# Normalized self-attention and block-quantized gated feed-forward over sixteen sequences

A Trainium2 kernel in raw Bass, and a series of changes to it. Each change is traced through the code, then its result is given.

The kernel runs as three blocks: `first_block` prepares the first two sequences, `attention_block` walks the 16 batches, and `ffn_block` walks 64 row tiles. In attention each batch has four quads of four heads, and each quad has four steps. The tensor queue makes scores in PSUM, the scalar queue takes their exponentials and copies the weighted values out, and the gpsimd queue adds the two halves of those values before they are turned. Row maxima go through DRAM and return as `max_stack`, while the feed-forward block software-pipelines statistics, normalization, quantization, gating and the down projection over buffers of two. Within a block, order between engines is kept by explicit semaphore counts, most of them computed from the batch, quad, step or tile index.

## The inputs

The reference program's inputs, by name, type and shape:

~~~text
L0_attn_x: float32 [16, 512, 256]
L0_attn_w_att_val: float32 [16, 16, 16]
L0_attn_wv_w: float32 [256, 256]
L0_attn_wv_b: float32 [256]
L0_attn_out_w: float32 [256, 256]
L0_attn_out_b: float32 [256]
L0_ffn_w_gate: float32 [704, 256]
L0_ffn_w_up: float32 [704, 256]
L0_ffn_w_down: float32 [256, 704]
~~~

## The kernel

This version passes the check below. Parts that the changes do not touch are left out, as marked.

~~~python
import concourse.bass as bass
from concourse import mybir
from contextlib import ExitStack
F32 = mybir.dt.float32
F32R = mybir.dt.float32r
ALU = mybir.AluOpType
ACT = mybir.ActivationFunctionType
AX = mybir.AxisListType
P = 128
B, T, E = 16, 512, 256
H, D = 16, 16
I = 704
TT = T // P
TILES = B * TT
HALVES = E // P
HH = H // HALVES
QUAD = 4
QUADS = H // QUAD
PAIRS = 2
ROWS = 2
BLK = 16
VW = 32
KM = 4 * D
STORES = (4 + 2) * 16
SLABS = 2 * I // P * HALVES + HALVES * ((I + P - 1) // P)
UNIT = 3
UNITS = B - 2
FK = [(k * P, min(P, I - k * P)) for k in range((I + P - 1) // P)]
CH = I // 2
SHIFT_MIN = 2.0 ** 22 + 2
TIE_DOWN = 1.0 - 2.0 ** -22
SCALE_MIN = 1e-12
EPS = 1e-5
def spread(ap, n):
    return ap.unsqueeze(2).broadcast_to([ap.shape[0], ap.shape[1], n])
# ... lines 36 to 41 left out
def wait(eng, semaphore, count):
    if not (isinstance(count, int) and count <= 0):
        eng.wait_ge(semaphore, count)
# ... lines 45 to 52 left out
def build(nc, x, w_att, wv_w, wv_b, out_w, out_b, w_gate, w_up, w_down, out):
    def dram(name, shape, dt):
        return nc.dram_tensor(name, shape, dt, kind="Internal").ap()
# ... lines 56 to 61 left out
    with whole:
        def sb(name, shape, dt=F32, ctx=whole):
            return ctx.enter_context(nc.sbuf_tensor(name, shape, dt))
# ... lines 65 to 76 left out
        sems = {n: whole.enter_context(nc.semaphore(n)) for n in
# ... lines 78 to 116 left out
def first_block(nc, ctx, x, w_att, wv_w, wv_b, out_w, out_b,
                xn, splits, v_dense, stats, mean_var, rstd, minus_half, eps, ident, x_all, out_T, out_bias,
                x_rows, q_rows, sems, qw_cols, vw_T, v_bias, q_stack, x_stack):
    def sb(name, shape, dt=F32):
        return ctx.enter_context(nc.sbuf_tensor(name, shape, dt))
    def pb(name, shape):
        return ctx.enter_context(nc.psum_tensor(name, shape, F32))
    def sem(name):
        return ctx.enter_context(nc.semaphore(name))
# ... lines 126 to 147 left out
    TURNS = [([vw_dh[:, n, a * P:(a + 1) * P] for a in range(HALVES) for n in range(HALVES)],
# ... lines 149 to 151 left out
    with nc.Block() as block:
        @block.sync
        def _(sp):
            def load_x(at, n, loaded):
                sp.dma_start(x_all[:, at * TT:(at + n) * TT, :],
                             x[at:at + n].rearrange("b (s p) e -> p (b s) e", p=P)).then_inc(loaded, 16)
            def store(a, dst, rows):
                for k, t in enumerate(rows):
                    sp.dma_start(dst[0:1, a, k].rearrange("o d h t -> (o d h) t"), t[:, a, :].bitcast(F32))\
                      .then_inc(stored[a], 16)
            load_x(0, 1, x_first)
            sp.dma_start(vw[:, :, :], wv_w.rearrange("(n p) e -> p n e", p=P)).then_inc(vw_loaded, 16)
            sp.dma_start(v_bias[:, :], wv_b.partition_broadcast(P)).then_inc(bias_loaded, 16)
            load_x(1, 1, x_second)
            sp.dma_start(ow[:, :, :], out_w.rearrange("(n p) e -> p n e", p=P)).then_inc(ow_loaded, 16)
            sp.dma_start(out_bias[:, :], out_b.partition_broadcast(P)).then_inc(bias_loaded, 16)
            for a in range(HALVES):
                sp.wait_ge(xl_done, a + 1)
                store(a, x_rows, (xh, xl, xl, xh))
            for a in range(HALVES):
                sp.wait_ge(ql_done, a + 1)
                store(a, q_rows, (qh, ql))
            sp.wait_ge(bias_loaded, 32)
            for g in range(2):
                load_stacks(sp, 0, g, x_stack, q_stack, x_rows, q_rows, stored, stack_loaded)
        @block.gpsimd
        def _(pool):
            pool.memset(ident[:, :], 0.0).then_inc(ident_zero, 1)
            pool.memset(qw[:, :, :], 0.0).then_inc(qw_zero, 1)
            pool.wait_ge(ident_zero, 1)
            pool.affine_select(out=ident[:, :], in_=ident[:, :], compare_op=ALU.not_equal, fill=1.0,
                               base=0, pattern=[[-1, P]], channel_multiplier=1).then_inc(ident_made, 1)
            pool.memset(minus_half[:, :], -0.5).then_inc(consts, 1)
            pool.memset(eps[:, :], EPS).then_inc(consts, 1)
            pool.wait_ge(vw_loaded, 16)
            for n in range(HALVES):
                pool.tensor_copy(vw_dh[:, n, :].rearrange("p (a d h) -> p a d h", d=D, h=HH),
                                 vw[:, n, :].rearrange("p (a h d) -> p a d h", d=D, h=HH)).then_inc(vw_ordered, 1)
            pool.wait_ge(consts, 2)
            for d in range(2):
                pool.wait_ge(mv_done, TT * (d + 1))
                wait(pool, xn_done, TT * d)
                pool.tensor_tensor(rstd[:, :], mean_var[:, :, 1], eps[:, :], ALU.add).then_inc(rstd_base, 1)
                pool.wait_ge(rstd_base, d + 1)
                pool.tensor_tensor(rstd[:, :], rstd[:, :], minus_half[:, :], ALU.pow).then_inc(rstd_done, 1)
        @block.scalar
        def _(act):
            def move(n):
                src, dst, _ = TURNS[n]
                act.wait_ge(turned, n + 1)
                rows = dst.shape[0]
                bank = turn_bank[n % 2][0:rows, 0:len(src), :]
                if len(dst.shape) == 2:
                    bank = bank.rearrange("p n t -> p (n t)")
                elif dst.shape[1] != len(src):
                    bank = bank.rearrange("p (a n) t -> p a (n t)", a=dst.shape[1])
                act.activation(dst, bank, ACT.Copy).then_inc(moved, 1)
            act.wait_ge(qw_zero, 1)
            for k in range(HH):
                act.dma_start(qw[k:P:HH, :, k * D:(k + 1) * D], w_att[k:H:HH].rearrange("a d e -> d a e"))\
                   .then_inc(qw_loaded, 16)
            move(0)
            for a in range(HALVES):
                act.wait_ge(x_turned, a + 1)
                act.activation(raw[:, a, :], x_bank[a][:, :], ACT.Copy).then_inc(x_copied, 1)
                act.activation(xh[:, a, :], x_bank[a][:, :], ACT.Copy).then_inc(xh_done, 1)
            for a in range(HALVES):
                act.wait_ge(q_made, a + 1)
                act.activation(qh[:, a, :], q_bank[a][:, :], ACT.Copy, scale=D ** -0.5).then_inc(qh_done, 1)
            move(1)
        @block.tensor
# ... lines 223 to 249 left out
        def _(dve):
            def statistics(d):
                wait(dve, mv_done, TT * d)
                for s in range(TT):
                    dve.bn_stats(stats[:, s, :], x_all[:, d * TT + s:d * TT + s + 1, :]).then_inc(bn_done, 1)
            def aggregate(d):
                dve.wait_ge(bn_done, TT * (d + 1))
                wait(dve, xn_done, TT * d)
                for s in range(TT):
                    dve.bn_aggr(mean_var[:, s, :], stats[:, s, :]).then_inc(mv_done, 1)
            def normalize(d):
                dve.wait_ge(rstd_done, d + 1)
# ... lines 262 to 293 left out
            for a in range(2):
                dve.wait_ge(v_made, a + 1)
                dve.tensor_tensor(v_dense[:, 2 * a:2 * a + 2, :], v_bank[a][:, :, :],
                                  v_bias[:, :].unsqueeze(1).broadcast_to([P, 2, E]), ALU.add).then_inc(v_done, 1)
def attention_block(nc, ctx, x, max_rows, w_gate, w_up, w_down, slabs, slabs_kept,
                    xn, splits, v_dense, stats, mean_var, rstd, minus_half, eps, ident,
                    x_all, out_T, out_bias, x_rows, q_rows, sems,
                    qw_cols, vw_T, v_bias, q_stack, x_stack):
    def sb(name, shape, dt=F32):
        return ctx.enter_context(nc.sbuf_tensor(name, shape, dt))
    def pb(name, shape):
        return ctx.enter_context(nc.psum_tensor(name, shape, F32))
    def sem(name):
        return ctx.enter_context(nc.semaphore(name))
# ... lines 308 to 331 left out
        sems[n] for n in ("bn_done", "mv_done", "rstd_base", "rstd_done", "xn_done", "xh_done",
                          "qh_done"))
    stored = [sems[f"stored{a}"] for a in range(HALVES)]
    x_loaded, ffn_loaded = sem("x_loaded"), sem("ffn_loaded")
    STACK = ROWS * 3 * 16
    pool_set, v_spread = sem("pool_set"), sem("v_spread")
    x_low, q_low, x_centred = sem("x_low"), sem("q_low"), sem("x_centred")
    bias_added, max_stored = sem("bias_added"), sem("max_stored")
    m_ready, m_used, m_split, m_low, m_turned = (
        sem(n) for n in ("m_ready", "m_used", "m_split", "m_low", "m_turned"))
    s_ready, p_ready, pv_done, pv_begun, pv_ended, pv_summed = (
        sem(n) for n in ("s_ready", "p_ready", "pv_done", "pv_begun", "pv_ended", "pv_summed"))
    misc_ready, kept_used, sum_used, recip_done = (
        sem(n) for n in ("misc_ready", "kept_used", "sum_used", "recip_done"))
    w_copied, w_loaded, w_stored = sem("w_copied"), sem("w_loaded"), sem("w_stored")
    w_peak, w_scaled, w_inverted, w_tied, w_in_units, w_magnified, w_shifted, w_unshifted, w_quantized = (
        sem(n) for n in ("w_peak", "w_scaled", "w_inverted", "w_tied", "w_in_units", "w_magnified",
                         "w_shifted", "w_unshifted", "w_quantized"))
    LAST = B * QUADS - 1
    IN_STEP = {(0, 1): ("x0", "rows3"), (0, 3): ("q0", "x1", "turn0"), (1, 1): ("weights", "rows0"), (1, 3): ("v0", "turn1"),
               (2, 1): ("q1", "rows1"), (2, 3): ("proj0",), (3, 1): ("v1",), (3, 3): ("proj1", "rows2")}
    ALL = [kind for kinds in IN_STEP.values() for kind in kinds]
    PREPARE = ("x0", "q0", "x1", "q1", "v0", "v1")
    FINISH = ("rows3", "turn0", "turn1", "proj0", "proj1")
    BY_ACT = [kind for kind in ALL if kind[0] in "xqw" or kind[:4] == "turn"]
    BY_DVE = [kind for kind in ALL if kind not in BY_ACT]
    IDLE_AFTER = (0, 2)
    TILES_IN_RING = []
    for g in range(QUADS):
        for j in range(TT):
            TILES_IN_RING += [("max", g, QUAD * j + k) for k in range(QUAD)]
            if j % 2 == 0:
                TILES_IN_RING.append(("pv", g, j // 2))
                if (g, j) == IDLE_AFTER:
                    TILES_IN_RING.append(None)
            else:
                TILES_IN_RING += IN_STEP[g, j]
    assert len(TILES_IN_RING) % len(ring) == 0
    AT = {tile: n for n, tile in enumerate(TILES_IN_RING) if tile}
    def bank(tile):
        return ring[AT[tile] % len(ring)]
    def stands(kind, b):
# ... lines 374 to 377 left out
        return {0: kind not in FINISH and kind != "weights", B - 1: kind not in PREPARE and kind != "weights",
                B: kind in FINISH}.get(b, True)
    def use(kind, b, kinds=ALL):
        order = [k for k in kinds if stands(k, b)]
        if isinstance(b, int):
# ... lines 383 to 408 left out
    def room(tiles, b):
        counts, sample = {}, {}
        for tile in tiles:
            n, c, probe = AT[tile], b, b if isinstance(b, int) else 2
            while True:
# ... lines 414 to 418 left out
                if in_ring(TILES_IN_RING[n], c):
                    semaphore, count = emptied(TILES_IN_RING[n], c)
                    size = emptied(TILES_IN_RING[n], probe)[1]
                    if semaphore not in counts or size > sample[semaphore]:
                        counts[semaphore], sample[semaphore] = count, size
                    break
        return list(counts.items())
    def prepared(c):
        return not isinstance(c, int) or c < B
    def quantizing(b):
        return not isinstance(b, int) or b < UNITS
    STATS = {(0, 2): (0, 1), (0, 3): (2, 3)}
    AGGREGATE = (1, 2)
    WEIGHTS = {(1, 3): "peak", (2, 0): "scale", (2, 1): "invert", (3, 0): "shift", (3, 1): "unshift"}
    POOL_STEP = {(0, 0): ("maxima", "values0", "halves", "x0"), (0, 1): ("values1",), (0, 3): ("values2", "values3"),
                 (1, 0): ("maxima", "q0"), (1, 1): ("halves", "x1"), (1, 3): ("deviation",), (2, 0): ("maxima", "normal0"),
                 (2, 1): ("halves", "normal1"), (2, 2): ("tie", "units"), (2, 3): ("q1", "normal2"),
                 (3, 0): ("maxima",), (3, 1): ("halves", "normal3"), (3, 2): ("quantized",)}
    ZEROED = 2
    POOL_SET = ZEROED + 3 + ROWS + 2 * QUADS
    COPIES = 12
    def head_of(place):
        return 2 * (place % ROWS) + place // ROWS
    with nc.Block() as block:
        @block.gpsimd
        def _(pool):
            def fill(n, at, value):
                wait(pool, pool_set, n)
                pool.memset(at, value).then_inc(pool_set, 1)
                return n + 1
            def set_up():
# ... lines 450 to 462 left out
            def deviation(d):
                pool.wait_ge(mv_done, TT * (d + 1))
                wait(pool, xn_done, TT * d)
                pool.tensor_tensor(rstd[:, :], mean_var[:, :, 1], eps[:, :], ALU.add).then_inc(rstd_base, 1)
                pool.wait_ge(rstd_base, d + 1)
                pool.tensor_tensor(rstd[:, :], rstd[:, :], minus_half[:, :], ALU.pow).then_inc(rstd_done, 1)
            def split_maxima(i, g, start):
# ... lines 470 to 476 left out
                pool.tensor_tensor(max_cols[u][:, n:2 * n].bitcast(F32R), neg_max[u][:, :],
                                   max_cols[u][:, 0:n], ALU.subtract).then_inc(m_low, 1)
            def ready_values(b, g, first):
                i = QUADS * b + g
                if not first:
                    pool.wait_ge(sum_used, uses_before(b, BY_DVE))
                pool.wait_ge(xn_done, TT * (b + 1))
                if not first:
                    pool.wait_ge(pv_done, 2 * (i - QUADS) + 2)
                at = x_all[:, bass.ds(i, 1), :].rearrange("p o e -> p (o e)")
                pool.tensor_tensor(at, at, out_bias[:, :], ALU.add).then_inc(bias_added, 1)
                pool.tensor_copy(v[g][:, :, :, 0:D], v_dense[:, :, g * QUAD * D:(g + 1) * QUAD * D]
                                 .rearrange("p s (h d) -> p s h d", d=D)).then_inc(v_spread, 1)
            def add_halves(i, g):
                pool.wait_ge(pv_begun, i + 1)
                pool.wait_ge(pv_ended, i + 1)
                for part in range(2):
                    at = slice(part * T // 2, (part + 1) * T // 2)
                    pool.tensor_tensor(pv_rows[g % 2][:, at], pv_more[:, at], pv_rows[g % 2][:, at], ALU.add)\
                        .then_inc(pv_summed, 1)
            def split(kind, b):
                a = int(kind[1])
                at, high, low, high_done, low_done = (
                    (raw_x[a], xh, xl, xh_done, x_low) if kind[0] == "x" else
                    (raw_q, qh, ql, qh_done, q_low))
                pool.wait_ge(kept_used, use(kind, b, BY_ACT) + 1)
                pool.wait_ge(stored[a], STORES * (b + 1))
                pool.tensor_tensor(high[:, a, :], at[:, :], one[:, :].broadcast_to([P, T]), ALU.mult).then_inc(high_done, 1)
                pool.wait_ge(high_done, HALVES * (b + 1) + a + 1)
                pool.tensor_tensor(low[:, a, :], at[:, :], high[:, a, :].bitcast(F32), ALU.subtract)\
                    .then_inc(low_done, 1)
            def normalize(d, s):
# ... lines 509 to 513 left out
                pool.tensor_tensor(x_mid[:, :], x_all[:, bass.ds(d * TT + s, 1), :].rearrange("p o e -> p (o e)"),
                                   mean_var[:, s, 0:1].broadcast_to([P, E]), ALU.subtract).then_inc(x_centred, 1)
                pool.wait_ge(x_centred, TT * (d - 2) + s + 1)
                pool.tensor_tensor(xn[:, s, :].rearrange("p (a d h) -> p a d h", d=D, h=HH),
# ... lines 518 to 569 left out
        def _(sp):
            def store(c, a, dst, name, rows):
                sp.wait_ge(x_low if name[0] == "x" else q_low, HALVES * (c - 1) + a + 1)
                for k, t in enumerate(rows):
                    sp.dma_start(dst[bass.ds(c, 1), a, k].rearrange("o d h t -> (o d h) t"),
# ... lines 575 to 578 left out
            def batch(b):
                last = isinstance(b, int) and b == B - 1
                for g in range(QUADS):
                    i = QUADS * b + g
                    if not last:
                        if g % 2 == 0:
                            store_half(b + 1, g // 2)
                        sp.wait_ge(s_ready, QUAD * TT * (i + 1))
                        load_stacks(sp, b + 1, g, x_stack, q_stack, x_rows, q_rows, stored, stack_loaded)
                        if g == 3 and quantizing(b + 1):
# ... lines 589 to 620 left out
            batch(B - 1)
            sp.wait_ge(ffn_loaded, 16 * (HALVES + len(FK)))
        @block.tensor
        def _(pe):
# ... lines 625 to 635 left out
            def key_scores(i, g, j, p, start):
                if not (start and j == 0):
                    pe.wait_ge(p_ready, QUAD * (TT * i + j - 1) + ROWS * p + ROWS)
                for m in range(ROWS):
                    pe.matmul(scores[ROWS * p + m][:, :], row_tile(x_stack[g], m)[:, p, j * P:(j + 1) * P],
# ... lines 641 to 644 left out
            def weigh_values(b, g, second):
# ... lines 646 to 652 left out
                for j in steps:
                    pe.wait_ge(p_ready, QUAD * (TT * i + j + 1))
                    for k in range(QUAD):
                        h = head_of(k)
# ... lines 657 to 667 left out
                    m = pe.matmul(out[:, :], qw_cols[:, a, :], raw_x[a][:, :], start=True, stop=True)
                else:
                    pe.wait_ge(kept_used, use("x1", c - 1, BY_ACT) + 1)
                    for half in range(2):
                        s = 2 * a + half
                        for n in range(HALVES):
                            m = pe.matmul(out[:, half * E:(half + 1) * E], raw_x[n][:, s * P:(s + 1) * P],
                                          vw_T[:, n, :], start=(n == 0), stop=(n == HALVES - 1))
                m.then_inc(misc_ready, 1)
            def finish(kind, b):
                out, a = bank(kind), int(kind[4])
                if kind[:4] == "rows":
                    for s in range(TT):
                        if s % 2 == 0:
                            pe.wait_ge(pv_summed, 2 * (QUADS * (b - (a == 3)) + a) + s // 2 + 1)
                        m = pe.transpose(out[:, s * P:(s + 1) * P], pv_rows[a % 2][:, s * P:(s + 1) * P],
                                         ident[:, :])
                elif kind[:4] == "turn":
                    if a == 0:
                        pe.wait_ge(sum_used, uses_before(b, BY_DVE))
                    else:
                        pe.wait_ge(sum_used, use("rows3", b, BY_DVE) + 1)
                    for s in range(TT):
                        m = pe.transpose(out[:, s * P:(s + 1) * P], o_rows[:, s, a * P:(a + 1) * P],
                                         ident[:, :])
                else:
                    pe.wait_ge(kept_used, use("turn1", b, BY_ACT) + 1)
                    for half in range(2):
                        t = 2 * a + half
                        for n in range(HALVES):
                            m = pe.matmul(out[:, half * E:(half + 1) * E], o_T[n][:, t * P:(t + 1) * P],
                                          out_T[:, n, :], start=(n == 0), stop=(n == HALVES - 1))
                m.then_inc(misc_ready, 1)
# ... lines 701 to 706 left out
            def other(kind, b):
                for semaphore, count in room([kind], b):
                    pe.wait_ge(semaphore, count)
                if kind == "weights":
                    turn_weights(b)
                elif kind in PREPARE:
                    prepare(kind, b + 1)
                else:
                    finish(kind, b)
            def quad(b, g, first, last):
                i = QUADS * b + g
                start = first and g == 0
                ahead = not (last and g >= 2)
                for j in range(TT):
                    if ahead:
                        max_scores(b, g, PAIRS * j)
                    if j == 0:
                        pe.wait_ge(max_loaded[g], 16 * ROWS * (b + 1))
                    for p in range(PAIRS):
                        key_scores(i, g, j, p, start)
                    if ahead:
                        max_scores(b, g, PAIRS * j + 1)
                    if j == 0 and not start:
                        weigh_values(b, g, True)
                    if j == 2:
                        weigh_values(b, g, False)
                    for kind in IN_STEP.get((g, j), ()):
                        if stands(kind, b):
                            other(kind, b)
# ... lines 736 to 741 left out
            pe.wait_ge(pool_set, POOL_SET)
            batch(0)
            with pe.Fori(1, B - 3) as b:
                batch(b)
            batch(B - 3)
            batch(B - 2)
            batch(B - 1)
            weigh_values(B, 0, True)
            for kind in [kind for kind in ALL if kind in FINISH]:
                other(kind, B)
        @block.scalar
        def _(act):
            def exponentials(i, j, start):
                for k in range(QUAD):
                    act.wait_ge(s_ready, QUAD * (TT * i + j) + k + 1)
                    if k == 0 and j % 2 == 0 and not start:
                        act.wait_ge(pv_done, 2 * (i - 1) + 1 + j // 2)
                    act.activation(probs[j][:, k, :], scores[k][:, :], ACT.Exp).then_inc(p_ready, 1)
            def end_half(i, g):
                act.wait_ge(pv_done, 2 * i + 2)
                wait(act, pv_summed, 2 * i)
                act.activation(pv_more[:, :], bank(("pv", (g + 1) % QUADS, 0))[:, :], ACT.Copy).then_inc(pv_ended, 1)
            def begin_half(i, g):
                act.wait_ge(pv_done, 2 * i + 1)
                act.activation(pv_rows[g % 2][:, :], bank(("pv", g, 1))[:, :], ACT.Copy).then_inc(pv_begun, 1)
            def turn(kind, b):
                act.wait_ge(misc_ready, use(kind, b) + 1)
                act.activation(o_T[int(kind[4])][:, :], bank(kind)[:, :], ACT.Copy).then_inc(kept_used, 1)
            def keep_weights(b):
                act.wait_ge(misc_ready, use("weights", b) + 1)
                act.wait_ge(w_stored, 16 * b)
                act.activation(w_turned[:, :], bank("weights")[:, 0:UNIT * P], ACT.Copy).then_inc(kept_used, 1)
            def weight_magnitude(b):
                act.wait_ge(w_in_units, b + 1)
                act.activation(w_level[:, :], w_units[:, :], ACT.Abs, scale=2.0 ** 22).then_inc(w_magnified, 1)
            def keep(kind, c):
                a = int(kind[1])
                act.wait_ge(misc_ready, use(kind, c - 1) + 1)
                if kind[0] == "x":
                    wait(act, x_low, HALVES * (c - 2) + a + 1)
                    act.activation(raw_x[a][:, :], bank(kind)[:, :], ACT.Copy).then_inc(kept_used, 1)
                else:
                    wait(act, q_low, HALVES * (c - 1) + a)
                    act.activation(raw_q[:, :], bank(kind)[:, :], ACT.Copy, scale=D ** -0.5).then_inc(kept_used, 1)
            def quad(b, g, first, last):
                i = QUADS * b + g
                for j in range(TT):
                    exponentials(i, j, first and g == 0)
                    if j == 0 and not (first and g == 0):
                        end_half(i - 1, (g - 1) % QUADS)
                    if j == 2:
                        begin_half(i, g)
                    for kind in IN_STEP.get((g, j), ()):
                        if stands(kind, b) and kind[:4] == "turn":
                            turn(kind, b)
                        if stands(kind, b) and kind[0] in "xq":
                            keep(kind, b + 1)
                        if stands(kind, b) and kind == "weights":
                            keep_weights(b)
                    if (g, j) == (2, 3) and quantizing(b):
                        weight_magnitude(b)
                    if (g, j) == (1, 0) and prepared(b + 3):
                        act.wait_ge(bn_done, TT * (b + 3))
                        load_x(b + 3)
                    if j == 0 and not (last and g == 3):
                        store_maxima(i + 1, (g + 1) % QUADS)
                    if j == 1 and not (last and g == 3):
                        load_maxima(i + 1, (g + 1) % QUADS)
            def store_maxima(i, g):
                act.wait_ge(m_turned, i + 1)
                act.dma_start(max_rows[bass.ds(i, 1)].rearrange("o c r t -> (o r) c t"), max_turned[g % 2][:, :])\
                   .then_inc(max_stored, 16)
            def load_maxima(i, g):
                act.wait_ge(max_stored, 16 * (i + 1))
                if isinstance(i, int) and i < 2:
                    act.wait_ge(pool_set, ZEROED)
                rows = max_rows[bass.ds(i, 1)].rearrange("o (l h s) r t -> (o l) h (s r t)", l=2, h=QUAD)
                for m in range(ROWS):
                    act.dma_start(max_stack[g % 2][KM * m:KM * m + 2, :, :].bitcast(F32),
                                  rows[:, PAIRS * m:PAIRS * m + PAIRS, :]).then_inc(max_loaded[g], 16)
            def load_x(c):
                act.dma_start(x_all[:, bass.ds(TT * c, TT), :],
                             x[bass.ds(c, 1)].rearrange("o (s p) e -> p (o s) e", p=P)).then_inc(x_loaded, 16)
# ... lines 825 to 827 left out
            def copy_weights():
# ... lines 829 to 839 left out
                act.dma_start(slabs[HALVES * full:HALVES * full + HALVES, 0:rest].rearrange("a p c -> p a c"),
                              w_gate[full * P:I, :].rearrange("p (a c) -> p a c", c=P)).then_inc(w_copied, 16)
                act.dma_start(slabs[HALVES * full:HALVES * full + HALVES, rest:P].rearrange("a p c -> p a c"),
                              w_up[0:P - rest, :].rearrange("p (a c) -> p a c", c=P)).then_inc(w_copied, 16)
# ... lines 844 to 848 left out
                part = w_down[:, full * P:I].rearrange("(n p) c -> p n c", p=P)
                act.dma_start(last[:, :, 0:rest], part).then_inc(w_copied, 16)
                act.dma_start(last[:, :, rest:P], part[:, :, 0:P - rest]).then_inc(w_copied, 16)
                for a in range(HALVES):
                    n = (UNITS * UNIT - SLABS) // HALVES
# ... lines 854 to 869 left out
        def _(dve):
            def reduce_max(i, g, k):
# ... lines 872 to 874 left out
                tile = bank(("max", (g - 2) % QUADS, k))
                dve.wait_ge(m_ready, QUAD * TT * i + k + 1)
                dve.tensor_reduce(neg_max[g % 2][:, at:at + 1], tile[:, :],
                                  AX.X, ALU.max, negate=True).then_inc(m_used, 1)
# ... lines 879 to 883 left out
            def statistics(d, tiles):
                wait(dve, mv_done, TT * d)
                dve.wait_ge(x_loaded, 16 * (d - 1))
                for s in tiles:
                    dve.bn_stats(stats[:, s, :], x_all[:, bass.ds(d * TT + s, 1), :]).then_inc(bn_done, 1)
            def aggregate_waits(d):
                dve.wait_ge(bn_done, TT * (d + 1))
                wait(dve, xn_done, TT * d)
            def aggregate():
                for s in range(TT):
                    dve.bn_aggr(mean_var[:, s, :], stats[:, s, :]).then_inc(mv_done, 1)
            def weights(task, b):
                if task == "peak":
# ... lines 897 to 911 left out
            def keep_values(kind, c):
                a = int(kind[1])
                dve.wait_ge(misc_ready, use(kind, c - 1) + 1)
                wait(dve, v_spread, QUADS * c)
                dve.tensor_tensor(v_dense[:, 2 * a:2 * a + 2, :], bank(kind)[:, :].rearrange("p (s e) -> p s e", e=E),
                                  v_bias[:, :].unsqueeze(1).broadcast_to([P, 2, E]), ALU.add)\
# ... lines 918 to 934 left out
            def other(kind, b):
                if kind[0] == "v":
                    keep_values(kind, b + 1)
                elif kind[:4] == "rows":
                    weigh_rows(kind, b)
                elif kind[:4] == "proj":
                    add_residual(kind, b)
            def quad(b, g, first, last):
                i = QUADS * b + g
                ahead = not (last and g >= 2)
                turning = not (last and g == 3)
                norm = prepared(b + 2)
                for j in range(TT):
                    for s in range(TT):
                        if s == 2 and norm and (g, j) == AGGREGATE:
                            aggregate_waits(b + 2)
                        if ahead:
                            reduce_max(i + 2, (g + 2) % QUADS, TT * j + s)
                        if s == 2 and quantizing(b) and (g, j) in WEIGHTS:
                            weights(WEIGHTS[g, j], b)
                        if j == 0 and s == 3 and turning:
                            turn_maxima(i + 1, (g + 1) % QUADS, first and g == 0)
                        if s == 2 and norm and (g, j) == AGGREGATE:
                            aggregate()
                    for kind in IN_STEP.get((g, j), ()):
                        if stands(kind, b):
                            other(kind, b)
                    if norm and (g, j) in STATS:
                        statistics(b + 2, STATS[g, j])
# ... lines 964 to 979 left out
def ffn_block(nc, ctx, x_all, ident, minus_half, eps, gate_up_T, down_T, out):
    def sb(name, shape, dt=F32):
        return ctx.enter_context(nc.sbuf_tensor(name, shape, dt))
    def pb(name, shape):
        return ctx.enter_context(nc.psum_tensor(name, shape, F32))
    def sem(name):
        return ctx.enter_context(nc.semaphore(name))
# ... lines 987 to 1007 left out
    MOVES = 2
    S = 6
    SLICES = [min(at, I - P) for at, _ in FK]
    SHARED = P - FK[-1][1]
    padded = sem("padded")
    ROUNDS = (-5, (1, TILES // 4 - 2), TILES + 2, 4)
    def exists(n):
        return not isinstance(n, int) or 0 <= n < TILES
    with nc.Block() as block:
        @block.gpsimd
        def _(pool):
            def deviation(n, u):
                pool.wait_ge(f_mv, n + 1)
                wait(pool, f_xn, n - 1)
                pool.tensor_tensor(rstd[u][:, :], mean_var[u][:, 1:2], eps[:, 0:1], ALU.add)\
                    .then_inc(f_base, 1)
                pool.wait_ge(f_base, n + 1)
                pool.tensor_tensor(rstd[u][:, :], rstd[u][:, :], minus_half[:, 0:1], ALU.pow)\
                    .then_inc(f_rstd, 1)
            def scale_back(n, level, scale, out, step, freed, freed_by, done):
                pool.wait_ge(step, S * (n + 1))
                wait(pool, freed, freed_by)
                pool.tensor_tensor(blocks(out), blocks(level), spread(scale, BLK), ALU.mult).then_inc(done, 1)
            def body(n, u):
                if exists(n + 5):
                    deviation(n + 5, 1 - u)
                if exists(n):
                    scale_back(n, h_level[u][:, :], h_scale[u][:, :], hq[u][:, :], h_step,
                               h_turned, 2 * (n - 1), h_quantized)
                if exists(n + 3):
                    scale_back(n + 3, x_level[1 - u][:, :], x_scale[1 - u][:, :], xq[1 - u][:, :], x_step,
                               x_turned, n + 2, x_quantized)
            pool.memset(down_T[-1][0:SHARED, :], 0.0).then_inc(padded, 1)
            rounds(pool, body, *ROUNDS)
        @block.vector
        def _(dve):
            def amax(n, src, scale, step, freed):
                wait(dve, freed, n - 1)
                dve.tensor_reduce(scale, blocks(src), AX.X, ALU.max, apply_absolute_value=True)\
                   .then_inc(step, 1)
# ... lines 1048 to 1058 left out
            def shift(n, mag, units, level, step, mag_done):
                dve.wait_ge(mag_done, n + 1)
                dve.scalar_tensor_tensor(out=level, in0=mag, scalar=SHIFT_MIN, in1=units,
                                         op0=ALU.max, op1=ALU.subtract).then_inc(step, 1)
            def unshift(n, mag, level, step):
                dve.wait_ge(step, S * n + 5)
                dve.scalar_tensor_tensor(out=level, in0=mag, scalar=SHIFT_MIN, in1=level,
                                         op0=ALU.max, op1=ALU.subtract).then_inc(step, 1)
            def body(n, u):
# ... lines 1068 to 1071 left out
                for k in range(2):
                    if has_h:
                        dve.wait_ge(gu_made, 4 * n + 3 + k)
                        dve.wait_ge(gate_done, 2 * n + k + 1)
                        wait(dve, h_step, S * (n - 1) - 2)
                        dve.tensor_tensor(h[u][:, k * CH:(k + 1) * CH], gu_bank[2 + k][:, :],
                                          gate[u][:, k, :], ALU.mult).then_inc(h_made, 1)
# ... lines 1079 to 1096 left out
                if has_stats:
                    wait(dve, f_mv, n + 4)
                    dve.bn_stats(stats[w][:, :], x_all[:, bass.ds(n + 5, 1), :]).then_inc(f_bn, 1)
                if exists(n + 4):
                    dve.wait_ge(f_rstd, n + 5)
                    wait(dve, x_step, S * (n + 3) - 2)
                    dve.tensor_scalar(xn[u][:, :], x_all[:, bass.ds(n + 4, 1), :].rearrange("p o e -> p (o e)"),
                                      mean_var[u][:, 0:1], rstd[u][:, :], ALU.subtract, ALU.mult)\
                       .then_inc(f_xn, 1)
                if exists(n - 2):
                    dve.wait_ge(y_made, n - 1)
                    at = x_all[:, bass.ds(n - 2, 1), :].rearrange("p o e -> p (o e)")
                    dve.tensor_tensor(at, y_bank[:, :], at, ALU.add).then_inc(y_added, 1)
                if has_h:
                    shift(n, hs[3], hs[2], hs[4], h_step, h_mag_done)
                if has_stats and has_x:
                    dve.wait_ge(f_bn, n + 6)
                if has_x:
                    shift(m, xs[3], xs[2], xs[4], x_step, x_mag_done)
                if has_stats:
                    if not has_x:
                        dve.wait_ge(f_bn, n + 6)
                    dve.bn_aggr(mean_var[w][:, :], stats[w][:, :]).then_inc(f_mv, 1)
                if has_h:
                    unshift(n, hs[3], hs[4], h_step)
                if has_x:
                    unshift(m, xs[3], xs[4], x_step)
            rounds(dve, body, *ROUNDS)
        @block.scalar
        def _(act):
            def magnitude(n, units, mag, step, done):
                act.wait_ge(step, S * n + 4)
                act.activation(mag, units, ACT.Abs, scale=2.0 ** 22).then_inc(done, 1)
            def body(n, u):
                if exists(n - 1):
                    for k in range(2):
                        act.wait_ge(h_turned, 2 * (n - 1) + k + 1)
                        n_slices = len(SLICES[4 * k:4 * k + 4])
                        act.activation(h_T[1 - u][:, 4 * k:4 * k + n_slices, :], h_bank[k][:, 0:n_slices, :],
                                       ACT.Copy).then_inc(h_moved, 1)
                for k in range(2):
                    if exists(n + 1):
                        act.wait_ge(gu_made, 4 * (n + 1) + k + 1)
                        if k == 0:
                            wait(act, h_made, 2 * n)
                        act.activation(gate[1 - u][:, k, :], gu_bank[k][:, :], ACT.Silu).then_inc(gate_done, 1)
                    if k == 0 and exists(n):
                        magnitude(n, h_units[u][:, :], h_mag[u][:, :], h_step, h_mag_done)
                    if k == 0 and exists(n + 3):
                        magnitude(n + 3, x_units[1 - u][:, :], x_mag[1 - u][:, :], x_step, x_mag_done)
                if exists(n + 2):
                    act.wait_ge(x_turned, n + 3)
                    act.activation(x_T[u][:, :, :], x_bank[:, :, :], ACT.Copy).then_inc(x_moved, 1)
            rounds(act, body, *ROUNDS)
        @block.tensor
        def _(pe):
            def turn_x(n, u):
                pe.wait_ge(x_quantized, n + 1)
                wait(pe, x_moved, n)
                for a in range(HALVES):
                    m = pe.transpose(x_bank[:, a, :], xq[u][:, a * P:(a + 1) * P], ident[:, :])
                m.then_inc(x_turned, 1)
            def gate_up(n, u):
                pe.wait_ge(x_moved, n + 1)
                for c in range(4):
                    if c < 2:
                        wait(pe, gate_done, 2 * (n - 1) + c + 1)
                    else:
                        wait(pe, h_made, 2 * (n - 1) + c - 1)
                    for a in range(HALVES):
                        m = pe.matmul(gu_bank[c][:, :], x_T[u][:, a, :], gate_up_T[:, a, c * CH:(c + 1) * CH],
                                      start=(a == 0), stop=(a == HALVES - 1))
                    m.then_inc(gu_made, 1)
            def turn_h(n, u):
                pe.wait_ge(h_quantized, n + 1)
                for k in range(2):
                    wait(pe, h_moved, MOVES * (n - 1) + (1 if k == 0 else MOVES))
                    for s, at in enumerate(SLICES[4 * k:4 * k + 4]):
                        m = pe.transpose(h_bank[k][:, s, :], hq[u][:, at:at + P], ident[:, :])
                    m.then_inc(h_turned, 1)
            def down(n, u):
                wait(pe, y_added, n)
                for k in range(len(SLICES)):
                    if k % 4 == 0:
                        pe.wait_ge(h_moved, MOVES * n + (1 if k == 0 else MOVES))
                    m = pe.matmul(y_bank[:, :], h_T[u][:, k, :], down_T[k][:, :],
                                  start=(k == 0), stop=(k == len(SLICES) - 1))
                m.then_inc(y_made, 1)
            def body(n, u):
                if exists(n - 1):
                    turn_h(n - 1, 1 - u)
                if exists(n + 1):
                    gate_up(n + 1, 1 - u)
                if exists(n + 2):
                    turn_x(n + 2, u)
                if exists(n - 1):
                    down(n - 1, 1 - u)
            pe.wait_ge(padded, 1)
            rounds(pe, body, *ROUNDS)
        @block.sync
        def _(sp):
            rows = out.rearrange("b (s p) e -> p (b s) e", p=P)
            with sp.Fori(0, TILES) as n:
                sp.wait_ge(y_added, n + 1)
                sp.dma_start(rows[:, bass.ds(n, 1), :], x_all[:, bass.ds(n, 1), :]).then_inc(stored, 16)
            sp.wait_ge(stored, 16 * TILES)
_INS = ['L0_attn_x', 'L0_attn_w_att_val', 'L0_attn_wv_w', 'L0_attn_wv_b', 'L0_attn_out_w', 'L0_attn_out_b',
        'L0_ffn_w_gate', 'L0_ffn_w_up', 'L0_ffn_w_down']
_OUTS = [((16, 512, 256), 'float32')]
def kernel(**inputs):
# ... lines 1207 to 1212 left out
    for name in _INS:
        a = _np.ascontiguousarray(inputs[name])
        arrays[f"in_{name}_dram"] = a
        args.append(nc.dram_tensor(f"in_{name}_dram", a.shape, _mybir.dt.from_np(a.dtype), kind="ExternalInput").ap())
    for i, (shape, dtype) in enumerate(_OUTS):
        dt = _mybir.dt.from_np(_np.dtype(dtype))
        args.append(nc.dram_tensor(f"out_{i}_dram", shape, dt, kind="ExternalOutput").ap())
# ... lines 1220 to 1224 left out
~~~

## The check

Each version is built for the chip and then run in the instruction-level simulator with its race detector on. The run must end, and the outputs must be finite and agree with the reference within bounds. A version can fail by a data race (a PSUM bank conflict among them), a semaphore race, a deadlock, NaN or inf, wrong values, a read of memory that it has not written, or a refusal by the build. The simulator fills memory that was never written with NaN and refuses most reads of bytes that still belong to an earlier tile.

## Change 1, to the kernel above

~~~diff
--- before.py
+++ after.py
@@ -490,10 +490,8 @@
             def add_halves(i, g):
                 pool.wait_ge(pv_begun, i + 1)
                 pool.wait_ge(pv_ended, i + 1)
-                for part in range(2):
-                    at = slice(part * T // 2, (part + 1) * T // 2)
-                    pool.tensor_tensor(pv_rows[g % 2][:, at], pv_more[:, at], pv_rows[g % 2][:, at], ALU.add)\
-                        .then_inc(pv_summed, 1)
+                pool.tensor_tensor(pv_rows[g % 2][:, :], pv_more[:, :], pv_rows[g % 2][:, :], ALU.add)\
+                    .then_inc(pv_summed, 1)
             def split(kind, b):
                 a = int(kind[1])
                 at, high, low, high_done, low_done = (
@@ -677,9 +675,8 @@
             def finish(kind, b):
                 out, a = bank(kind), int(kind[4])
                 if kind[:4] == "rows":
+                    pe.wait_ge(pv_summed, QUADS * (b - (a == 3)) + a + 1)
                     for s in range(TT):
-                        if s % 2 == 0:
-                            pe.wait_ge(pv_summed, 2 * (QUADS * (b - (a == 3)) + a) + s // 2 + 1)
                         m = pe.transpose(out[:, s * P:(s + 1) * P], pv_rows[a % 2][:, s * P:(s + 1) * P],
                                          ident[:, :])
                 elif kind[:4] == "turn":
@@ -759,7 +756,7 @@
                     act.activation(probs[j][:, k, :], scores[k][:, :], ACT.Exp).then_inc(p_ready, 1)
             def end_half(i, g):
                 act.wait_ge(pv_done, 2 * i + 2)
-                wait(act, pv_summed, 2 * i)
+                wait(act, pv_summed, i)
                 act.activation(pv_more[:, :], bank(("pv", (g + 1) % QUADS, 0))[:, :], ACT.Copy).then_inc(pv_ended, 1)
             def begin_half(i, g):
                 act.wait_ge(pv_done, 2 * i + 1)
~~~

The change makes add_halves sum pv_more into pv_rows with one instruction instead of two, so pv_summed rises once per quad, and the waits in finish and end_half are renumbered. Two things are to be checked: whether every wait on pv_summed counts one increment per quad, and whether the single wait in finish covers all columns of pv_rows that its transposes read.

`add_halves(i, g)` now issues one `tensor_tensor`, which raises `pv_summed` by 1. "halves" stands once per quad in `POOL_STEP`, at (0, 0), (1, 1), (2, 1) and (3, 1), so the sums of quads 0 to i leave the count at i + 1. In `finish`, `QUADS * (b - (a == 3)) + a + 1` is 4b + 1 for rows0 and 4b for rows3, whose quad lies in batch b - 1. At b = 16 rows3 asks for 64, the number of quads. `end_half(i, g)` asks for i, the sum of quad i - 1, which read `pv_more` before this overwrite. Each wait counts one per quad.

The instruction writes `pv_rows[g % 2][:, :]`, 512 columns, and the transposes read four slices of 128. The Trainium skill's GPSIMD Engine Reference says an instruction completes only when all eight cores have drained their reads and writes. The increment is attached to it and the wait now precedes the loop over `s`, so all 512 columns have landed before the first transpose.

Verdict: it passes the check.

Result: the version passed the check.

## Change 2, on top of change 1

~~~diff
--- before.py
+++ after.py
@@ -1107,13 +1107,13 @@
                 if has_h:
                     shift(n, hs[3], hs[2], hs[4], h_step, h_mag_done)
                 if has_stats and has_x:
-                    dve.wait_ge(f_bn, n + 6)
+                    dve.wait_ge(f_bn, n + 5)
                 if has_x:
                     shift(m, xs[3], xs[2], xs[4], x_step, x_mag_done)
                 if has_stats:
                     if not has_x:
-                        dve.wait_ge(f_bn, n + 6)
-                    dve.bn_aggr(mean_var[w][:, :], stats[w][:, :]).then_inc(f_mv, 1)
+                        dve.wait_ge(f_bn, n + 5)
+                    dve.bn_aggr(mean_var[u][:, :], stats[u][:, :]).then_inc(f_mv, 1)
                 if has_h:
                     unshift(n, hs[3], hs[4], h_step)
                 if has_x:
@@ -1128,9 +1128,15 @@
                 if exists(n - 1):
                     for k in range(2):
                         act.wait_ge(h_turned, 2 * (n - 1) + k + 1)
-                        n_slices = len(SLICES[4 * k:4 * k + 4])
-                        act.activation(h_T[1 - u][:, 4 * k:4 * k + n_slices, :], h_bank[k][:, 0:n_slices, :],
-                                       ACT.Copy).then_inc(h_moved, 1)
+                        slices = FK[4 * k:4 * k + 4]
+                        full = sum(w == P for _, w in slices)
+                        a = act.activation(h_T[1 - u][:, 4 * k:4 * k + full, :], h_bank[k][:, 0:full, :],
+                                           ACT.Copy)
+                        a.then_inc(h_moved, 1)
+                        if full < len(slices):
+                            w = slices[-1][1]
+                            act.activation(h_T[1 - u][0:w, 4 * k + full, :], h_bank[k][0:w, full, :],
+                                           ACT.Copy).then_inc(h_moved, 1)
                 for k in range(2):
                     if exists(n + 1):
                         act.wait_ge(gu_made, 4 * (n + 1) + k + 1)
~~~

The change makes bn_aggr use index u with a lower f_bn count, and splits the scalar copy into h_T by the slice widths in FK. Two things are to be checked: whether bn_aggr reads and fills the stats and mean_var buffers of the tile that deviation next takes, and whether the copies give down every h_T row it multiplies, with MOVES increments of h_moved per tile.

In the body for n, the vector queue issues `dve.bn_stats(stats[w][:, :], ...)` on tile n + 5 and later `bn_aggr`. In the version it starts from, `bn_aggr` fills `mean_var[w]`, and `deviation(n + 5, 1 - u)` takes that tile from `mean_var[1 - u]`, so w is 1 - u. `ROUNDS` begins at n = -5, where n + 5 is tile 0.

In that first body, of the two `stats` buffers, only `stats[w]` has been written, while the changed `bn_aggr` reads `stats[u]`. The wait asks `f_bn` for n + 5 = 0 and holds nothing back; `stats[u]` gets its first write in body -4. The simulator refuses this read. A chip would aggregate stale bytes and leave `mean_var[1 - u]` unfilled for `deviation`.

The copies hold a second fault. `FK` ends with width 64, so `h_T[1 - u][0:w, 4 * k + full, :]` fills 64 rows of slice 5, yet `down` multiplies 128, and `h_moved` rises 3 times per tile against `MOVES = 2`. Those copies need `exists(n - 1)`, n of at least 1, so the statistics read comes first.

Verdict: it reads memory that it has not written, or goes out of bounds.

Result: the version read memory that it had not written, or went out of bounds.

~~~text
RuntimeError: Attempt to read data for sbuf tensor f_stats1 (id: 72) accessed memory that's potentially conflicting with
  - qw_cols (line 64, 
~~~

## Change 3, on top of change 1

~~~diff
--- before.py
+++ after.py
@@ -434,6 +434,7 @@
                  (1, 0): ("maxima", "q0"), (1, 1): ("halves", "x1"), (1, 3): ("deviation",), (2, 0): ("maxima", "normal0"),
                  (2, 1): ("halves", "normal1"), (2, 2): ("tie", "units"), (2, 3): ("q1", "normal2"),
                  (3, 0): ("maxima",), (3, 1): ("halves", "normal3"), (3, 2): ("quantized",)}
+    LOAD_MAXIMA = 2
     ZEROED = 2
     POOL_SET = ZEROED + 3 + ROWS + 2 * QUADS
     COPIES = 12
@@ -748,8 +749,10 @@
                 other(kind, B)
         @block.scalar
         def _(act):
-            def exponentials(i, j, start):
+            def exponentials(i, j, start, between=None):
                 for k in range(QUAD):
+                    if k == QUAD // 2 and between is not None:
+                        between()
                     act.wait_ge(s_ready, QUAD * (TT * i + j) + k + 1)
                     if k == 0 and j % 2 == 0 and not start:
                         act.wait_ge(pv_done, 2 * (i - 1) + 1 + j // 2)
@@ -783,7 +786,9 @@
             def quad(b, g, first, last):
                 i = QUADS * b + g
                 for j in range(TT):
-                    exponentials(i, j, first and g == 0)
+                    loading = j == LOAD_MAXIMA and not (last and g == 3)
+                    exponentials(i, j, first and g == 0,
+                                 (lambda: load_maxima(i + 1, (g + 1) % QUADS)) if loading else None)
                     if j == 0 and not (first and g == 0):
                         end_half(i - 1, (g - 1) % QUADS)
                     if j == 2:
@@ -802,8 +807,6 @@
                         load_x(b + 3)
                     if j == 0 and not (last and g == 3):
                         store_maxima(i + 1, (g + 1) % QUADS)
-                    if j == 1 and not (last and g == 3):
-                        load_maxima(i + 1, (g + 1) % QUADS)
             def store_maxima(i, g):
                 act.wait_ge(m_turned, i + 1)
                 act.dma_start(max_rows[bass.ds(i, 1)].rearrange("o c r t -> (o r) c t"), max_turned[g % 2][:, :])\
~~~

The change moves the load_maxima call from the end of step 1 to the middle of the exponentials of step LOAD_MAXIMA. Two things are to be checked: whether max_loaded still rises without the scalar queue and the tensor queue each waiting on the other, and whether all reads of max_stack[(g + 1) % 2] by the earlier quad have ended when load_maxima overwrites it.

The tensor queue waits for `max_loaded[g]` at `j == 0` of each quad. `between()` for quad i + 1 now runs in step 2 of quad i before k = 2, after the scalar queue has waited for `s_ready` at 16i + 10. Those two scores come from `key_scores` with p = 0, which waits for `p_ready` at 16i + 6, reached by the exponentials of step 1. The step 2 wait for `pv_done` at 2i was already passed in `end_half(i - 1, ...)` at step 0. `load_maxima` then needs `max_stored` at 16(i + 2), from the store that this queue issued at step 0. No count comes from behind the next `max_loaded` wait, and each call still adds 2 × 16, matching `16 * ROWS`.

The load writes `max_stack[(g + 1) % 2]`, the buffer of quad i - 1. `s_ready` rises by 16 per quad, so 16i covers every score of quad i - 1, and 16i + 10 has been seen. The Trainium skill's TensorE page says matmuls complete in program order, so those reads have ended. Quad i uses the other buffer.

Verdict: it passes the check.

Result: the version passed the check.
